# Overlapping successive embedding-row gathers on the GpSimd queue of the bilinear tower

A Trainium2 kernel in raw Bass, reviewed for correctness before it was run.

## The reference

~~~python
import numpy as np
import jax
import jax.numpy as jnp
def _softmax(x, axis=-1):
    return jax.nn.softmax(x, axis=axis)
def _gelu(x):
    return jax.nn.gelu(x, approximate=True)
def _silu(x):
    return jax.nn.silu(x)
def _sigmoid(x):
    return jax.nn.sigmoid(x)
def _layernorm(x, axis=-1, eps=1e-05):
    m = jnp.mean(x, axis=axis, keepdims=True)
    v = jnp.var(x, axis=axis, keepdims=True)
    return (x - m) / jnp.sqrt(v + eps)
def _scatter_add(tgt, idx, src, axis=0):
    return tgt.at[idx].add(src)
def _segment_sum(src, seg, n):
    return jax.ops.segment_sum(src, seg, n)
kernel_name = 'mk_dlrm_tower_d1_rec_r8_b513ad'
def setup_inputs(seed: int=0):
    np.random.seed(seed)
    _w = jnp.asarray
    def _rec_inputs():
        import jax
        import jax.numpy as jnp
        _tk = jax.random.key(seed)
        dense_ctx = jax.random.normal(jax.random.fold_in(_tk, 190), (2048, 16), jnp.float32)
        ids = jnp.stack([jax.random.randint(jax.random.fold_in(_tk, 200 + f), (2048,), 0, v, jnp.int32) for f, v in enumerate([125000, 125000, 125000, 1000, 1000, 1250, 1250, 12500, 1250, 12500, 1250, 1250, 1250, 1250, 1000, 1000, 12500, 12500, 12500, 1000, 1250, 1250, 12500, 1250, 1250, 1000, 12500, 1250, 1250, 1000, 1000, 1000, 1000, 1000, 1250, 1250, 1000, 1000, 1250, 1000])], axis=1)
        tbl_0 = 0.05 * jax.random.normal(jax.random.fold_in(_tk, 500 + 0), (125000, 64), jnp.float32)
        tbl_1 = 0.05 * jax.random.normal(jax.random.fold_in(_tk, 500 + 1), (125000, 64), jnp.float32)
        tbl_2 = 0.05 * jax.random.normal(jax.random.fold_in(_tk, 500 + 2), (125000, 64), jnp.float32)
        tbl_3 = 0.05 * jax.random.normal(jax.random.fold_in(_tk, 500 + 3), (1000, 64), jnp.float32)
        tbl_4 = 0.05 * jax.random.normal(jax.random.fold_in(_tk, 500 + 4), (1000, 64), jnp.float32)
        tbl_5 = 0.05 * jax.random.normal(jax.random.fold_in(_tk, 500 + 5), (1250, 64), jnp.float32)
        tbl_6 = 0.05 * jax.random.normal(jax.random.fold_in(_tk, 500 + 6), (1250, 64), jnp.float32)
        tbl_7 = 0.05 * jax.random.normal(jax.random.fold_in(_tk, 500 + 7), (12500, 64), jnp.float32)
        tbl_8 = 0.05 * jax.random.normal(jax.random.fold_in(_tk, 500 + 8), (1250, 64), jnp.float32)
        tbl_9 = 0.05 * jax.random.normal(jax.random.fold_in(_tk, 500 + 9), (12500, 64), jnp.float32)
        tbl_10 = 0.05 * jax.random.normal(jax.random.fold_in(_tk, 500 + 10), (1250, 64), jnp.float32)
        tbl_11 = 0.05 * jax.random.normal(jax.random.fold_in(_tk, 500 + 11), (1250, 64), jnp.float32)
        tbl_12 = 0.05 * jax.random.normal(jax.random.fold_in(_tk, 500 + 12), (1250, 64), jnp.float32)
        tbl_13 = 0.05 * jax.random.normal(jax.random.fold_in(_tk, 500 + 13), (1250, 64), jnp.float32)
        tbl_14 = 0.05 * jax.random.normal(jax.random.fold_in(_tk, 500 + 14), (1000, 64), jnp.float32)
        tbl_15 = 0.05 * jax.random.normal(jax.random.fold_in(_tk, 500 + 15), (1000, 64), jnp.float32)
        tbl_16 = 0.05 * jax.random.normal(jax.random.fold_in(_tk, 500 + 16), (12500, 64), jnp.float32)
        tbl_17 = 0.05 * jax.random.normal(jax.random.fold_in(_tk, 500 + 17), (12500, 64), jnp.float32)
        tbl_18 = 0.05 * jax.random.normal(jax.random.fold_in(_tk, 500 + 18), (12500, 64), jnp.float32)
        tbl_19 = 0.05 * jax.random.normal(jax.random.fold_in(_tk, 500 + 19), (1000, 64), jnp.float32)
        tbl_20 = 0.05 * jax.random.normal(jax.random.fold_in(_tk, 500 + 20), (1250, 64), jnp.float32)
        tbl_21 = 0.05 * jax.random.normal(jax.random.fold_in(_tk, 500 + 21), (1250, 64), jnp.float32)
        tbl_22 = 0.05 * jax.random.normal(jax.random.fold_in(_tk, 500 + 22), (12500, 64), jnp.float32)
        tbl_23 = 0.05 * jax.random.normal(jax.random.fold_in(_tk, 500 + 23), (1250, 64), jnp.float32)
        tbl_24 = 0.05 * jax.random.normal(jax.random.fold_in(_tk, 500 + 24), (1250, 64), jnp.float32)
        tbl_25 = 0.05 * jax.random.normal(jax.random.fold_in(_tk, 500 + 25), (1000, 64), jnp.float32)
        tbl_26 = 0.05 * jax.random.normal(jax.random.fold_in(_tk, 500 + 26), (12500, 64), jnp.float32)
        tbl_27 = 0.05 * jax.random.normal(jax.random.fold_in(_tk, 500 + 27), (1250, 64), jnp.float32)
        tbl_28 = 0.05 * jax.random.normal(jax.random.fold_in(_tk, 500 + 28), (1250, 64), jnp.float32)
        tbl_29 = 0.05 * jax.random.normal(jax.random.fold_in(_tk, 500 + 29), (1000, 64), jnp.float32)
        tbl_30 = 0.05 * jax.random.normal(jax.random.fold_in(_tk, 500 + 30), (1000, 64), jnp.float32)
        tbl_31 = 0.05 * jax.random.normal(jax.random.fold_in(_tk, 500 + 31), (1000, 64), jnp.float32)
        tbl_32 = 0.05 * jax.random.normal(jax.random.fold_in(_tk, 500 + 32), (1000, 64), jnp.float32)
        tbl_33 = 0.05 * jax.random.normal(jax.random.fold_in(_tk, 500 + 33), (1000, 64), jnp.float32)
        tbl_34 = 0.05 * jax.random.normal(jax.random.fold_in(_tk, 500 + 34), (1250, 64), jnp.float32)
        tbl_35 = 0.05 * jax.random.normal(jax.random.fold_in(_tk, 500 + 35), (1250, 64), jnp.float32)
        tbl_36 = 0.05 * jax.random.normal(jax.random.fold_in(_tk, 500 + 36), (1000, 64), jnp.float32)
        tbl_37 = 0.05 * jax.random.normal(jax.random.fold_in(_tk, 500 + 37), (1000, 64), jnp.float32)
        tbl_38 = 0.05 * jax.random.normal(jax.random.fold_in(_tk, 500 + 38), (1250, 64), jnp.float32)
        tbl_39 = 0.05 * jax.random.normal(jax.random.fold_in(_tk, 500 + 39), (1000, 64), jnp.float32)
        _rk = jax.random.fold_in(_tk, 7)
        W_top1 = 0.0354441 * jax.random.normal(jax.random.fold_in(_tk, 801), (796, 512), jnp.float32)
        W_top2 = 0.0441942 * jax.random.normal(jax.random.fold_in(_tk, 802), (512, 256), jnp.float32)
        W_top3 = 0.0625 * jax.random.normal(jax.random.fold_in(_tk, 803), (256, 1), jnp.float32)
        b_top1 = jnp.zeros((512,), jnp.float32)
        b_top2 = jnp.zeros((256,), jnp.float32)
        return (dense_ctx, ids, tbl_0, tbl_1, tbl_2, tbl_3, tbl_4, tbl_5, tbl_6, tbl_7, tbl_8, tbl_9, tbl_10, tbl_11, tbl_12, tbl_13, tbl_14, tbl_15, tbl_16, tbl_17, tbl_18, tbl_19, tbl_20, tbl_21, tbl_22, tbl_23, tbl_24, tbl_25, tbl_26, tbl_27, tbl_28, tbl_29, tbl_30, tbl_31, tbl_32, tbl_33, tbl_34, tbl_35, tbl_36, tbl_37, tbl_38, tbl_39, W_top1, b_top1, W_top2, b_top2, W_top3)
    dense_ctx, ids, tbl_0, tbl_1, tbl_2, tbl_3, tbl_4, tbl_5, tbl_6, tbl_7, tbl_8, tbl_9, tbl_10, tbl_11, tbl_12, tbl_13, tbl_14, tbl_15, tbl_16, tbl_17, tbl_18, tbl_19, tbl_20, tbl_21, tbl_22, tbl_23, tbl_24, tbl_25, tbl_26, tbl_27, tbl_28, tbl_29, tbl_30, tbl_31, tbl_32, tbl_33, tbl_34, tbl_35, tbl_36, tbl_37, tbl_38, tbl_39, W_top1, b_top1, W_top2, b_top2, W_top3 = _rec_inputs()
    def _L0_rec_setup():
        import jax, jax.numpy as jnp
        import numpy as np
        B, N, E = (1024, 40, 64)
        P = N * (N - 1) // 2
        def _pair_indices(n):
            row, col = ([], [])
            for i in range(n - 1):
                for j in range(i + 1, n):
                    row.append(i)
                    col.append(j)
            return (np.asarray(row), np.asarray(col))
        key = jax.random.key(seed)
        k1, k2 = jax.random.split(key)
        inputs = jax.random.normal(k1, (B, N, E), dtype=jnp.float32)
        std = float(np.sqrt(2.0 / (E + E)))
        param = jax.random.normal(k2, (E, P, E), dtype=jnp.float32) * std
        return {'inputs': inputs, 'param': param}
    _L0_rec_all = _L0_rec_setup()
    _L0_rec_in = {k: v for k, v in _L0_rec_all.items() if k in ('param',)}
    del _L0_rec_all
    return {'dense_ctx': dense_ctx, 'ids': ids, 'tbl_0': tbl_0, 'tbl_1': tbl_1, 'tbl_2': tbl_2, 'tbl_3': tbl_3, 'tbl_4': tbl_4, 'tbl_5': tbl_5, 'tbl_6': tbl_6, 'tbl_7': tbl_7, 'tbl_8': tbl_8, 'tbl_9': tbl_9, 'tbl_10': tbl_10, 'tbl_11': tbl_11, 'tbl_12': tbl_12, 'tbl_13': tbl_13, 'tbl_14': tbl_14, 'tbl_15': tbl_15, 'tbl_16': tbl_16, 'tbl_17': tbl_17, 'tbl_18': tbl_18, 'tbl_19': tbl_19, 'tbl_20': tbl_20, 'tbl_21': tbl_21, 'tbl_22': tbl_22, 'tbl_23': tbl_23, 'tbl_24': tbl_24, 'tbl_25': tbl_25, 'tbl_26': tbl_26, 'tbl_27': tbl_27, 'tbl_28': tbl_28, 'tbl_29': tbl_29, 'tbl_30': tbl_30, 'tbl_31': tbl_31, 'tbl_32': tbl_32, 'tbl_33': tbl_33, 'tbl_34': tbl_34, 'tbl_35': tbl_35, 'tbl_36': tbl_36, 'tbl_37': tbl_37, 'tbl_38': tbl_38, 'tbl_39': tbl_39, 'W_top1': W_top1, 'b_top1': b_top1, 'W_top2': W_top2, 'b_top2': b_top2, 'W_top3': W_top3, 'L0_rec_param': _L0_rec_in['param']}
def reference(dense_ctx, ids, tbl_0, tbl_1, tbl_2, tbl_3, tbl_4, tbl_5, tbl_6, tbl_7, tbl_8, tbl_9, tbl_10, tbl_11, tbl_12, tbl_13, tbl_14, tbl_15, tbl_16, tbl_17, tbl_18, tbl_19, tbl_20, tbl_21, tbl_22, tbl_23, tbl_24, tbl_25, tbl_26, tbl_27, tbl_28, tbl_29, tbl_30, tbl_31, tbl_32, tbl_33, tbl_34, tbl_35, tbl_36, tbl_37, tbl_38, tbl_39, W_top1, b_top1, W_top2, b_top2, W_top3, L0_rec_param):
    import jax
    import jax.numpy as jnp
    def _L0_rec_ref(inputs, param):
        import jax, jax.numpy as jnp
        import numpy as np
        B, N, E = (1024, 40, 64)
        P = N * (N - 1) // 2
        def _pair_indices(n):
            row, col = ([], [])
            for i in range(n - 1):
                for j in range(i + 1, n):
                    row.append(i)
                    col.append(j)
            return (np.asarray(row), np.asarray(col))
        n = inputs.shape[1]
        rowidx, colidx = _pair_indices(n)
        p = inputs[:, rowidx]
        q = inputs[:, colidx]
        out = jnp.einsum('bie,fie,bif->bi', p, param, q)
        return out[:, None, :]
    e = jnp.stack([tbl_0[ids[:, 0]], tbl_1[ids[:, 1]], tbl_2[ids[:, 2]], tbl_3[ids[:, 3]], tbl_4[ids[:, 4]], tbl_5[ids[:, 5]], tbl_6[ids[:, 6]], tbl_7[ids[:, 7]], tbl_8[ids[:, 8]], tbl_9[ids[:, 9]], tbl_10[ids[:, 10]], tbl_11[ids[:, 11]], tbl_12[ids[:, 12]], tbl_13[ids[:, 13]], tbl_14[ids[:, 14]], tbl_15[ids[:, 15]], tbl_16[ids[:, 16]], tbl_17[ids[:, 17]], tbl_18[ids[:, 18]], tbl_19[ids[:, 19]], tbl_20[ids[:, 20]], tbl_21[ids[:, 21]], tbl_22[ids[:, 22]], tbl_23[ids[:, 23]], tbl_24[ids[:, 24]], tbl_25[ids[:, 25]], tbl_26[ids[:, 26]], tbl_27[ids[:, 27]], tbl_28[ids[:, 28]], tbl_29[ids[:, 29]], tbl_30[ids[:, 30]], tbl_31[ids[:, 31]], tbl_32[ids[:, 32]], tbl_33[ids[:, 33]], tbl_34[ids[:, 34]], tbl_35[ids[:, 35]], tbl_36[ids[:, 36]], tbl_37[ids[:, 37]], tbl_38[ids[:, 38]], tbl_39[ids[:, 39]]], axis=1)
    z = _L0_rec_ref(e, L0_rec_param)
    z = z.reshape(z.shape[0], -1)
    h = jnp.concatenate([z, dense_ctx], axis=1)
    h = jnp.maximum(h @ W_top1 + b_top1, 0.0)
    h = jnp.maximum(h @ W_top2 + b_top2, 0.0)
    y = h @ W_top3
    return y
_drawn_inputs = setup_inputs
def setup_inputs(seed=0):
    import zlib
    import numpy as np
    out = dict(_drawn_inputs(seed))
    spreads = {'b_top1': (0.0, 0.1), 'b_top2': (0.0, 0.1)}
    factors = {}
    for name, (base, spread) in spreads.items():
        noise = np.random.default_rng([zlib.crc32(name.encode()), seed]).standard_normal(out[name].shape)
        drawn = base * np.exp(spread * noise) if base else spread * noise
        out[name] = jnp.asarray(drawn.astype(out[name].dtype))
    for name, factor in factors.items():
        out[name] = (out[name] * factor).astype(out[name].dtype)
    return out
~~~

## The kernel before

This version passed the check below.

~~~python
from contextlib import ExitStack
import concourse.bass as bass
from concourse import mybir
F32 = mybir.dt.float32
I32 = mybir.dt.int32
ALU = mybir.AluOpType
ACT = mybir.ActivationFunctionType
AX = mybir.AxisListType
P = 128
E = 64
FIELDS = 40
BATCH = 2048
DENSE = 16
H1, H2 = 512, 256
TILES = FIELDS // 2
NB = 512
CHUNKS = BATCH // NB
BT = NB // P
FIXED = 4
UNITS = [(m, k) for m in range(TILES) for k in range(FIXED if m >= FIXED else 0, m + m % 2)]
NU = len(UNITS)
BLOCKS = [(u, jj) for u, (m, k) in enumerate(UNITS) for jj in ((0, 1) if k < m else (0,))]
NBLK = len(BLOCKS)
BLOCKS_OF = [[b for b, (v, _) in enumerate(BLOCKS) if v == u] for u in range(NU)]
WIDES = [(m, t) for m in range(FIXED, TILES) for t in range(BT)]
NW = len(WIDES)
WIDE_PAIRS = 4 * FIXED
ALL_TILES = CHUNKS * TILES
IDX = FIELDS * BT
PIECE = 12
W_SLOTS = 3
G_SLOTS = 6
RING = 7
PROD_SLOTS = 12
WIDE_SLOTS = 4
REDUCE_LAG = 4
COLS = 4
SUMS = 2 * COLS
GROUPS = -(-NBLK // SUMS)
GROUP_FIRST = [min(SUMS * g, NBLK) for g in range(GROUPS + 1)]
Z_FIRST = [0, 7, 13, 19, 25, GROUPS]
ZS = len(Z_FIRST) - 1
HALVES = WIDE_PAIRS * (TILES - FIXED) // P
ZT = ZS + HALVES
Z_SLOTS = ZT + 3
DENSE_TILE = 3
DENSE_AT = (24, 56)
DENSE_PART = 8
ONE_HOT = (4, 5, 6, 7)
SMALL = (3, 4, 14, 15, 19, 25, 29, 30)
OTHERS = [f for f in range(FIELDS) if f not in SMALL]
FIELD_AT = OTHERS[:2 * ONE_HOT[0]] + list(SMALL) + OTHERS[2 * ONE_HOT[0]:]
HOT_P, HOT_J, HOT_SPLIT = 125, 8, 112
HOT_AT = {0: (4, 5, 6), 2: (7,)}
FIRST_TILES = [4, 5, 6, 7, 0, 1, 2, 3]
KH1, KH2 = H1 // P, H2 // P
STEPS = KH1 + KH2 + 1
TILE_AT = [-23, -14, -14, -1, -1, 8, 8, 8, 20, 20, 29, 37, 56, 66, 75, 75, 112, 112, 150, 171]
STEP_AT = [33, 50, 90, 103, 126, 137, 165]
TURN_LAG = 14
GROUP_LAG = [8, 7, 6, 5, 7, 5, 3, 6, 5, 5, 5, 6, 6, 6, 5, 5, 4, 4, 4, 5, 4, 5, 4, 5, 4, 5, 5, 5, 4, 4, 4, 3, 5]
BEHIND_LAST = 8
def pair(i, j):
    return i * FIELDS - i * (i + 1) // 2 + j - i - 1
def order(c):
    units = [("unit", u) for u in range(NU)]
    wides = [("wide", v) for v in range(NW)]
    head = sum(m < FIXED for m, _ in UNITS)
    if c > 0:
        items = units[:head]
        spread = NU - head - BEHIND_LAST
        for v in range(NW - 1):
            items += [wides[v]] + units[head + spread * v // (NW - 1):head + spread * (v + 1) // (NW - 1)]
        return items + [wides[-1]] + units[head + spread:]
    hot = [item for item in units if UNITS[item[1]][0] in ONE_HOT]
    items = hot + units[:head]
    for m in range(FIXED, TILES):
        row = [item for item in units if UNITS[item[1]][0] == m and item not in hot]
        for t in range(BT):
            items += [wides[(m - FIXED) * BT + t]] + row[len(row) * t // BT:len(row) * (t + 1) // BT]
    return items
ORDERS = [order(c) for c in range(CHUNKS)]
ITEMS = [(c, kind, i) for c in range(CHUNKS) for kind, i in ORDERS[c]]
NI = NU + NW
ALL_ITEMS = len(ITEMS)
PLACE = {item: n for n, item in enumerate(ITEMS)}
def row_of(item):
    _, kind, i = item
    return UNITS[i][0] if kind == "unit" else WIDES[i][0]
FIRST_OF = {}
for _n, _item in enumerate(ITEMS):
    FIRST_OF.setdefault((_item[0], row_of(_item)), _n)
def weight_plan():
    columns, place, pieces, at = [], {}, [], {}
    for c in range(CHUNKS):
        first = True
        for kind, i in ORDERS[c]:
            if kind == "wide" and WIDES[i][1] > 0:
                place[c, kind, i] = place[c, kind, i - 1]
                pieces[place[c, kind, i][0]][2] = PLACE[c, kind, i]
                continue
            size = 1 if kind == "unit" else FIXED
            if first or pieces[-1][1] + size > PIECE:
                if first and c > 1:
                    start = NU + FIXED * (TILES - FIXED)
                else:
                    start = len(columns)
                if not first and c > 1:
                    start = pieces[-1][0] + pieces[-1][1]
                pieces.append([start, 0, 0])
                first = False
            piece = pieces[-1]
            place[c, kind, i] = len(pieces) - 1, piece[1]
            if c < 2:
                m = row_of((c, kind, i))
                columns += [(m, UNITS[i][1])] if kind == "unit" else [(m, k) for k in range(FIXED)]
            piece[1] += size
            piece[2] = max(piece[2], PLACE[c, kind, i])
    return columns, place, pieces
COLUMNS, WEIGHT_PLACE, PIECES = weight_plan()
MLP_BEHIND = 2 * W_SLOTS
IDX_BEHIND = {c: 2 + W_SLOTS + min(WEIGHT_PLACE[c - 1, kind, i][0] for kind, i in ORDERS[c - 1]) for c in range(2, CHUNKS)}
def through(n):
    return 2 * (n + 1)
def unit_place(c, u):
    first = [v for v in range(NU) if UNITS[v][0] in ONE_HOT] if c == 0 else []
    return first.index(u) if u in first else u + sum(v > u for v in first)
UNIT_ORDER = [sorted(range(NU), key=lambda u: unit_place(c, u)) for c in range(CHUNKS)]
UNIT_PLACE = [[UNIT_ORDER[c].index(u) for u in range(NU)] for c in range(CHUNKS)]
BLOCK_ORDER = [[b for u in UNIT_ORDER[c] for b in BLOCKS_OF[u]] for c in range(CHUNKS)]
def z_tile_of(g):
    return max(t for t in range(ZS) if Z_FIRST[t] <= g)
def group_of(b):
    return max(g for g in range(GROUPS) if GROUP_FIRST[g] <= b)
def z_row(b):
    t = z_tile_of(group_of(b))
    v = b - GROUP_FIRST[Z_FIRST[t]]
    return t, 32 * (v % COLS) + 2 * (v // COLS)
def pairs_of(b):
    u, jj = BLOCKS[b]
    m, k = UNITS[u]
    if k < m:
        return [(2 * k + f, 2 * m + jj) for f in range(2)]
    return [(2 * m - 2, 2 * m - 1), (2 * m, 2 * m + 1)]
def prep_at(tile):
    c, m = divmod(tile, TILES)
    if c == 0:
        first = FIRST_OF[0, 5 if m == 4 else max(m, 1)]
        return first if m <= ONE_HOT[-1] else first - m
    return c * NI + TILE_AT[m]
def group_at(group):
    c, g = divmod(group, GROUPS)
    return last_of_group(group) + GROUP_LAG[g]
def last_of_group(group):
    c, g = divmod(group, GROUPS)
    return PLACE[c, "unit", BLOCKS[BLOCK_ORDER[c][GROUP_FIRST[g + 1] - 1]][0]]
def groups_with(c, place):
    return c * GROUPS + group_of(BLOCK_ORDER[c].index(BLOCKS_OF[UNIT_ORDER[c][place]][-1])) + 1
def turn_at(half):
    c, h = divmod(half, HALVES)
    return PLACE[c, "wide", NW // HALVES * (h + 1) - 1] + TURN_LAG
def reduced_by_vector(c, v):
    m, t = WIDES[v]
    return c == 0 and (t == 3 and m < 12 or t == 1 and m < 8)
def fixed_slot(c):
    return c % 2 * FIXED
def slot_of(tile):
    c, m = divmod(tile, TILES)
    if m < FIXED:
        return fixed_slot(c) + m, c // 2 + 1
    n = c * (TILES - FIXED) + m - FIXED - len(ONE_HOT)
    return 2 * FIXED + n % G_SLOTS, n // G_SLOTS + 1
def last_reader(c, m):
    return max(PLACE[c, kind, i] for kind, i in ORDERS[c]
               if (m in UNITS[i] or UNITS[i] == (m + 1, m + 1) if kind == "unit" else m == WIDES[i][0]))
TILE_ORDER = FIRST_TILES + list(range(len(FIRST_TILES), ALL_TILES))
T_NUMBER = {tile: n for n, tile in enumerate(TILE_ORDER)}
GATHERED = [tile for tile in range(ALL_TILES) if tile not in ONE_HOT]
TILES_AT = {}
for _t in TILE_ORDER:
    TILES_AT.setdefault(prep_at(_t), []).append(_t)
STEPS_AT = {(_c + 1) * NI + STEP_AT[_s]: (_c, _s) for _c in range(CHUNKS - 1) for _s in range(STEPS)}
HALVES_ALL = CHUNKS * HALVES
TURNS_AT = {turn_at(_h): _h for _h in range(HALVES_ALL)}
Z_ORDER = [item for _, item in sorted(
    [(group_at(c * GROUPS + Z_FIRST[t + 1] - 1) + 0.5, (c, t)) for c in range(CHUNKS) for t in range(ZS)]
    + [(turn_at(h), (h // HALVES, ZS + h % HALVES)) for h in range(HALVES_ALL)])]
Z_NUMBER = {item: n for n, item in enumerate(Z_ORDER)}
def z_all(c):
    return max(Z_NUMBER[c, t] for t in range(ZT)) + 1
def bank_plan():
    takers = []
    for n in range(ALL_ITEMS):
        takers += [("tile", t) for t in TILES_AT.get(n, ())]
        if n in STEPS_AT:
            c, s = STEPS_AT[n]
            takers.append(("step", c * STEPS + s))
        if n in TURNS_AT:
            takers.append(("turn", TURNS_AT[n]))
        takers += [("item", n)] * 2
    takers.append(("step", (CHUNKS - 1) * STEPS))
    takers += [("turn", h) for h in range(HALVES_ALL) if turn_at(h) >= ALL_ITEMS]
    takers += [("step", (CHUNKS - 1) * STEPS + s) for s in range(1, STEPS)]
    banks, before, owner = {}, {}, [None] * RING
    for i, taker in enumerate(takers):
        banks.setdefault(taker, []).append(i % RING)
        before.setdefault(taker, []).append(owner[i % RING])
        owner[i % RING] = taker
    return banks, before
BANKS, BEFORE = bank_plan()
def tiles_of(item):
    c, kind, i = item
    if kind == "wide":
        return [*range(FIXED), WIDES[i][0]]
    m, k = UNITS[i]
    return [m, k] if k < m else [m, m - 1]
def tile_waits():
    waits, most = {}, 0
    for n, item in enumerate(ITEMS):
        need = max(T_NUMBER[item[0] * TILES + m] for m in tiles_of(item)) + 1
        if need > most:
            waits[n] = most = need
    return waits
TILE_WAITS = tile_waits()
def bilinear_tower(nc, tables, idx, hot_ids, dense_t, weights, w1z, b1c, w2p, b2c, w3c, out):
    with ExitStack() as ctx:
        def sb(name, shape, dt=F32):
            return ctx.enter_context(nc.sbuf_tensor(name, shape, dt))
        def ps(name, shape):
            return ctx.enter_context(nc.psum_tensor(name, shape, F32))
        def sem(name):
            return ctx.enter_context(nc.semaphore(name))
        idx_now = sb("idx_now", [P, 2, IDX], I32)
        rows = sb("rows", [P, 2 * FIXED + G_SLOTS, BT, 2 * E])
        e_t = sb("e_t", [P, TILES, NB])
        w = sb("w", [P, W_SLOTS, PIECE * P])
        prod = sb("prod", [P, PROD_SLOTS, 2, NB])
        wide_prod = sb("wide_prod", [P, WIDE_SLOTS, 2, NB])
        z_b = sb("z_b", [P, HALVES, BT, P])
        z_t = sb("z_t", [P, Z_SLOTS, NB])
        w1 = sb("w1", [P, ZT * H1])
        w2 = sb("w2", [P, KH1, H2])
        w3 = sb("w3", [P, KH2])
        b1 = sb("b1", [P, KH1])
        b2 = sb("b2", [P, KH2])
        h1 = sb("h1", [P, KH1, NB])
        h2 = sb("h2", [P, KH2, NB])
        ident = sb("ident", [P, P])
        strip = sb("strip", [P, 62])
        first_row = sb("first_row", [P, 1], I32)
        first_row_f = sb("first_row_f", [P, 1])
        y = h1[0:1, 0, :]
        hot_table = [z_t[0:HOT_P, q, :] for q in range(len(SMALL))]
        hot_idx = [(h1[:, q, :] if q < KH1 else h2[:, q - KH1, :] if q < KH1 + KH2
                    else z_t[:, q + len(SMALL) - KH1 - KH2, :]).bitcast(I32) for q in range(len(SMALL))]
        hot = [wide_prod[0:HOT_P, q // 2, q % 2, :] for q in range(2 * WIDE_SLOTS)]
        ring = ps("ring", [P, RING, NB])
        z_ps = ps("z_ps", [P, NB])
        consts = sem("consts")
        strip_written = sem("strip_written")
        idx_in = sem("idx_in")
        mlp_in = sem("mlp_in")
        gathered = [sem(f"gathered{i}") for i in range(2 * FIXED + G_SLOTS)]
        w_in = [sem(f"w_in{i}") for i in range(W_SLOTS)]
        dense_in = sem("dense_in")
        hot_in = [sem(f"hot_in{i}") for i in range(len(ONE_HOT))]
        hot_ready = sem("hot_ready")
        hot_used = sem("hot_used")
        rows_known = sem("rows_known")
        transposed = sem("transposed")
        e_ready = sem("e_ready")
        t_ready = sem("t_ready")
        t_free = sem("t_free")
        summed = sem("summed")
        reduced_s = sem("reduced_s")
        reduced_v = sem("reduced_v")
        turned = sem("turned")
        z_copied = sem("z_copied")
        step_ps = sem("step_ps")
        step_done = sem("step_done")
        y_out = sem("y_out")
        block = ctx.enter_context(nc.Block())
        def wait_reduced(engine, wides):
            by_vector = sum(reduced_by_vector(*divmod(v, NW)) for v in range(wides))
            if by_vector:
                engine.wait_ge(reduced_v, by_vector)
            if wides > by_vector:
                engine.wait_ge(reduced_s, wides - by_vector)
        @block.sync
        def _(sp):
            def load(piece):
                slot = piece % W_SLOTS
                start, n, _ = PIECES[piece]
                sp.dma_start(w[:, slot, :n * P], weights[:, start * P:(start + n) * P]).then_inc(w_in[slot], 16)
            def load_idx(c):
                sp.dma_start(idx_now[:, c % 2, :], idx[:, c * IDX:c * IDX + IDX]).then_inc(idx_in, 16)
            def load_tables(i):
                for h in range(2):
                    table = tables[2 * ONE_HOT[i] + h].rearrange("(p j) e -> p (j e)", j=HOT_J)
                    for part in (slice(0, HOT_SPLIT), slice(HOT_SPLIT, HOT_P)):
                        sp.dma_start(z_t[part, 2 * i + h, :], table[part, :]).then_inc(hot_in[i], 16)
            load_idx(0)
            for i in range(2):
                load_tables(i)
            load(0)
            for i in range(2, len(ONE_HOT)):
                load_tables(i)
            sp.wait_ge(transposed, T_NUMBER[0] + 1)
            load_idx(1)
            for piece in range(1, W_SLOTS):
                load(piece)
            for piece in range(W_SLOTS, len(PIECES)):
                sp.wait_ge(t_ready, through(PIECES[piece - W_SLOTS][2]))
                load(piece)
                if piece == MLP_BEHIND:
                    for dst, src in ((b1[:, :], b1c), (b2[:, :], b2c), (w3[:, :], w3c), (w2[:, :, :], w2p),
                                     (w1[:, :], w1z)):
                        sp.dma_start(dst, src).then_inc(mlp_in, 16)
                for c in range(2, CHUNKS):
                    if piece == IDX_BEHIND[c]:
                        sp.wait_ge(transposed, (c - 1) * TILES)
                        load_idx(c)
        @block.gpsimd
        def _(pool):
            nc.gpsimd.memset(ident[:, :], 0.0).then_inc(consts, 1)
            pool.wait_ge(consts, 1)
            nc.gpsimd.affine_select(out=ident[:, :], in_=ident[:, :], compare_op=ALU.not_equal, fill=1.0,
                                    base=0, pattern=[[-1, P]], channel_multiplier=1).then_inc(consts, 1)
            nc.gpsimd.iota(first_row[:, :], [[1, 1]], base=0, channel_multiplier=HOT_J).then_inc(rows_known, 1)
            pool.wait_ge(idx_in, 16)
            for tile in GATHERED:
                c, m = divmod(tile, TILES)
                slot, use = slot_of(tile)
                if c > 0 and m == 0:
                    pool.wait_ge(idx_in, 16 * (c + 1))
                if m < FIXED and use > 1:
                    pool.wait_ge(t_free, through(PLACE[c - 2, "wide", NW - 1]))
                elif use > 1:
                    last = max(t for t in GATHERED if t < tile and slot_of(t)[0] == slot)
                    pool.wait_ge(transposed, T_NUMBER[last] + 1)
                for f in range(2):
                    for t in range(BT):
                        col = (m * 2 + f) * BT + t
                        nc.gpsimd.indirect_dma_start(
                            out=rows[:, slot, t, E * f:E * f + E], out_offset=None, in_=tables[m * 2 + f],
                            in_offset=bass.IndirectOffsetOnAxis(ap=idx_now[:, c % 2, col:col + 1], axis=0),
                        ).then_inc(gathered[slot], 16)
                    if c > 0 or m > 0 or f > 0:
                        pool.wait_ge(gathered[slot], 16 * BT * (f + 1 + 2 * (use - 1)))
        @block.scalar
        def _(act):
            for i in range(len(ONE_HOT)):
                for h in range(2):
                    q = 2 * i + h
                    act.dma_start(hot_idx[q], hot_ids[q:q + 1, :].broadcast_to([P, NB])).then_inc(hot_in[i], 16)
            def prepare(tile):
                c, m = divmod(tile, TILES)
                act.wait_ge(transposed, T_NUMBER[tile] + 1)
                if c > 0:
                    act.wait_ge(t_free, through(last_reader(c - 1, m)))
                nc.scalar.activation(e_t[:, m, :], ring[:, BANKS["tile", tile][0], :], ACT.Copy).then_inc(e_ready, 1)
            def z_slot(c, t):
                number = Z_NUMBER[c, t]
                if number >= Z_SLOTS:
                    act.wait_ge(step_ps, Z_ORDER[number - Z_SLOTS][0] * STEPS + KH1)
                return number % Z_SLOTS
            def copy_z(c, t):
                slot = z_slot(c, t)
                act.wait_ge(summed, c * GROUPS + Z_FIRST[t + 1])
                nc.scalar.activation(z_t[:, slot, :], z_ps[:, :], ACT.Copy).then_inc(z_copied, 1)
                if t == DENSE_TILE:
                    act.wait_ge(z_copied, Z_NUMBER[c, t] + 1)
                    for part, row in enumerate(DENSE_AT):
                        act.dma_start(z_t[row:row + DENSE_PART, slot, :],
                                      dense_t[DENSE_PART * part:DENSE_PART * part + DENSE_PART,
                                              c * NB:c * NB + NB]).then_inc(dense_in, 16)
            def copy_half(half):
                c, h = divmod(half, HALVES)
                slot = z_slot(c, ZS + h)
                act.wait_ge(turned, half + 1)
                nc.scalar.activation(z_t[:, slot, :], ring[:, BANKS["turn", half][0], :],
                                     ACT.Copy).then_inc(z_copied, 1)
            def reduce(c, v):
                m, t = WIDES[v]
                h, first = divmod((m - FIXED) * WIDE_PAIRS, P)
                slot = (c * NW + v) % WIDE_SLOTS
                if v % (NW // HALVES) == 0 and c > 0:
                    act.wait_ge(turned, (c - 1) * HALVES + h + 1)
                act.wait_ge(t_free, through(PLACE[c, "wide", v]))
                for jj in range(2):
                    for i in range(2 * FIXED):
                        products = wide_prod[:, slot, jj, E * i:E * i + E]
                        col = first + 2 * FIXED * jj + i
                        last = nc.scalar.activation(products, products, ACT.Copy, accum_out=z_b[:, h, t, col:col + 1])
                last.then_inc(reduced_s, 1)
            def finish_step(c, s):
                src = ring[:, BANKS["step", c * STEPS + s][0], :]
                act.wait_ge(step_ps, c * STEPS + s + 1)
                if s < KH1:
                    if s == 0 and c > 0:
                        act.wait_ge(y_out, 16 * c)
                    nc.scalar.activation(h1[:, s, :], src, ACT.Relu, bias=b1[:, s:s + 1]).then_inc(step_done, 1)
                elif s < KH1 + KH2:
                    h = s - KH1
                    nc.scalar.activation(h2[:, h, :], src, ACT.Relu, bias=b2[:, h:h + 1]).then_inc(step_done, 1)
                else:
                    nc.scalar.activation(y, src[0:1, :], ACT.Copy).then_inc(step_done, 1)
                    act.wait_ge(step_done, (c + 1) * STEPS)
                    act.dma_start(out[:, c * NB:c * NB + NB], y).then_inc(y_out, 16)
            for n in range(ALL_ITEMS + max(GROUP_LAG) + 1):
                for tile in TILES_AT.get(n, ()):
                    prepare(tile)
                if n == NI:
                    act.wait_ge(mlp_in, 5 * 16)
                if n in STEPS_AT:
                    finish_step(*STEPS_AT[n])
                if n in TURNS_AT and n < ALL_ITEMS:
                    copy_half(TURNS_AT[n])
                for c, t in Z_ORDER:
                    if t < ZS and group_at(c * GROUPS + Z_FIRST[t + 1] - 1) == n:
                        copy_z(c, t)
                done = n - REDUCE_LAG
                if 0 <= done < ALL_ITEMS and ITEMS[done][1] == "wide":
                    c, _, v = ITEMS[done]
                    if not reduced_by_vector(c, v):
                        reduce(c, v)
            for half in range(HALVES_ALL):
                if turn_at(half) >= ALL_ITEMS:
                    copy_half(half)
            c = CHUNKS - 1
            for s in range(STEPS):
                finish_step(c, s)
            act.wait_ge(y_out, 16 * CHUNKS)
        @block.vector
        def _(dve):
            nc.vector.memset(strip[:, :], 0.0).then_inc(strip_written, 1)
            dve.wait_ge(strip_written, 1)
            nc.vector.memset(strip[0:E, 30:31], 1.0).then_inc(strip_written, 1)
            nc.vector.memset(strip[E:P, 31:32], 1.0).then_inc(strip_written, 1)
            def unit(n, c, u):
                m, k = UNITS[u]
                number = c * NU + UNIT_PLACE[c][u]
                if number >= PROD_SLOTS:
                    dve.wait_ge(summed, groups_with(*divmod(number - PROD_SLOTS, NU)))
                dst, banks = prod[:, number % PROD_SLOTS, :, :], BANKS["item", n]
                for j, bank in enumerate(banks):
                    dve.wait_ge(t_ready, 2 * n + j + 1)
                    if k == m:
                        half = slice(E * j, E * j + E)
                        nc.vector.tensor_tensor(dst[half, 0, :], ring[half, bank, :], e_t[half, m - 1 + j, :],
                                                ALU.mult).then_inc(t_free, 1)
                    else:
                        nc.vector.tensor_tensor(dst[:, j, :], ring[:, bank, :], e_t[:, k, :],
                                                ALU.mult).then_inc(t_free, 1)
            def wide(n, c, v):
                m, t = WIDES[v]
                number = c * NW + v
                if number >= WIDE_SLOTS:
                    wait_reduced(dve, number - WIDE_SLOTS + 1)
                dst = wide_prod[:, number % WIDE_SLOTS, :, :].rearrange("p j (k f) -> p j k f", k=FIXED)
                src = ring[:, :, :].rearrange("p b (k f) -> p b k f", k=FIXED)
                for j, bank in enumerate(BANKS["item", n]):
                    dve.wait_ge(t_ready, 2 * n + j + 1)
                    nc.vector.tensor_tensor(dst[:, j, :, :], src[:, bank, :, :],
                                            rows[:, fixed_slot(c):fixed_slot(c) + FIXED, t, :],
                                            ALU.mult).then_inc(t_free, 1)
            def reduce(n, c, v):
                m, t = WIDES[v]
                h, first = divmod((m - FIXED) * WIDE_PAIRS, P)
                if v % (NW // HALVES) < BT and c > 0:
                    dve.wait_ge(turned, (c - 1) * HALVES + h + 1)
                dve.wait_ge(t_free, through(n))
                nc.vector.tensor_reduce(z_b[:, h, t, first:first + WIDE_PAIRS],
                                        wide_prod[:, (c * NW + v) % WIDE_SLOTS, :, :].rearrange(
                                            "p j (i f) -> p (j i) f", f=E), AX.X, ALU.add).then_inc(reduced_v, 1)
            def one_hot(tile):
                i = ONE_HOT.index(tile)
                dve.wait_ge(hot_in[i], 6 * 16)
                for j in range(HOT_J):
                    for h in range(2):
                        number = (i * HOT_J + j) * 2 + h
                        if number >= len(hot):
                            before = number - len(hot)
                            if before % (2 * HOT_J) == 2 * HOT_J - 1:
                                dve.wait_ge(transposed, T_NUMBER[ONE_HOT[before // (2 * HOT_J)]] + 1)
                            else:
                                dve.wait_ge(hot_used, before + 1 - before // (2 * HOT_J))
                        nc.vector.tensor_scalar(hot[number % len(hot)], hot_idx[2 * i + h][0:HOT_P, :], first_row_f[0:HOT_P, :],
                                                float(j), ALU.subtract, ALU.is_equal).then_inc(hot_ready, 1)
            dve.wait_ge(rows_known, 1)
            nc.vector.tensor_copy(first_row_f[:, :], first_row[:, :]).then_inc(rows_known, 1)
            dve.wait_ge(rows_known, 2)
            for n, (c, kind, i) in enumerate(ITEMS):
                for tile in HOT_AT.get(n, ()):
                    one_hot(tile)
                if kind == "unit":
                    unit(n, c, i)
                else:
                    wide(n, c, i)
                if n > 0 and ITEMS[n - 1][1] == "wide" and reduced_by_vector(ITEMS[n - 1][0], ITEMS[n - 1][2]):
                    reduce(n - 1, ITEMS[n - 1][0], ITEMS[n - 1][2])
        @block.tensor
        def _(pe):
            pe.wait_ge(consts, 2)
            pe.wait_ge(strip_written, 3)
            def take_bank(taker, i=0):
                before, bank = BEFORE[taker][i], BANKS[taker][i]
                if before is not None:
                    kind, n = before
                    if kind == "turn":
                        pe.wait_ge(z_copied, Z_NUMBER[n // HALVES, ZS + n % HALVES] + 1)
                    elif kind == "item":
                        pe.wait_ge(t_free, 2 * n + BANKS[before].index(bank) + 1)
                    else:
                        pe.wait_ge(*{"tile": (e_ready, T_NUMBER.get(n, 0) + 1), "step": (step_done, n + 1)}[kind])
                return ring[:, bank, :]
            def look_up_tile(tile):
                i = ONE_HOT.index(tile)
                dst = take_bank(("tile", tile))
                pe.wait_ge(hot_in[i], 6 * 16)
                for j in range(HOT_J):
                    for h in range(2):
                        number = (i * HOT_J + j) * 2 + h
                        pe.wait_ge(hot_ready, number + 1)
                        last = nc.tensor.matmul(dst[E * h:E * h + E, :], hot_table[2 * i + h][:, E * j:E * j + E],
                                                hot[number % len(hot)], start=j == 0, stop=j == HOT_J - 1)
                        if (j, h) != (HOT_J - 1, 1):
                            last.then_inc(hot_used, 1)
                last.then_inc(transposed, 1)
            def transpose_tile(tile):
                slot, use = slot_of(tile)
                pe.wait_ge(gathered[slot], use * 2 * BT * 16)
                dst = take_bank(("tile", tile))
                for t in range(BT):
                    last = nc.tensor.transpose(dst[:, P * t:P * t + P], rows[:, slot, t, :], ident[:, :])
                last.then_inc(transposed, 1)
            def turn_half(half):
                wait_reduced(pe, (half + 1) * (NW // HALVES))
                dst = take_bank(("turn", half))
                for t in range(BT):
                    last = nc.tensor.transpose(dst[:, P * t:P * t + P], z_b[:, half % HALVES, t, :], ident[:, :])
                last.then_inc(turned, 1)
            def bilinear(n, c, kind, i):
                m = row_of((c, kind, i))
                if n in TILE_WAITS:
                    pe.wait_ge(e_ready, TILE_WAITS[n])
                piece, o = WEIGHT_PLACE[c, kind, i]
                slot = piece % W_SLOTS
                if o == 0:
                    pe.wait_ge(w_in[slot], 16 * (piece // W_SLOTS + 1))
                diagonal = kind == "unit" and UNITS[i][1] == m
                for b, jj in enumerate((1, 0) if diagonal else (0, 1)):
                    field = slice(E * jj, E * jj + E)
                    dst = take_bank(("item", n), b)
                    if kind == "unit":
                        nc.tensor.matmul(dst, w[field, slot, P * o:P * o + P],
                                         e_t[field, m - 1 if diagonal and b == 0 else m, :],
                                         start=True, stop=True).then_inc(t_ready, 1)
                    else:
                        t = WIDES[i][1]
                        nc.tensor.matmul(dst, e_t[field, m, P * t:P * t + P],
                                         w[field, slot, P * o:P * o + FIXED * P],
                                         start=True, stop=True).then_inc(t_ready, 1)
            def sum_group(group):
                c, g = divmod(group, GROUPS)
                t = z_tile_of(g)
                if g == Z_FIRST[t] and group > 0:
                    before = (c, t - 1) if t > 0 else (c - 1, ZS - 1)
                    pe.wait_ge(z_copied, Z_NUMBER[before] + 1)
                pe.wait_ge(t_free, through(last_of_group(group)))
                first, end = GROUP_FIRST[Z_FIRST[t]], GROUP_FIRST[Z_FIRST[t + 1]]
                for i in range(GROUP_FIRST[g], GROUP_FIRST[g + 1]):
                    b = BLOCK_ORDER[c][i]
                    u, jj = BLOCKS[b]
                    col, r = (b - first) % COLS, (b - first) // COLS
                    last = nc.tensor.matmul(z_ps[32 * col:32 * col + 32, :], strip[:, 30 - 2 * r:62 - 2 * r],
                                            prod[:, (c * NU + UNIT_PLACE[c][u]) % PROD_SLOTS, jj, :],
                                            start=i < first + COLS, stop=i + COLS >= end)
                last.then_inc(summed, 1)
            def layer1(c, h, t, dst, start, stop):
                return nc.tensor.matmul(dst, w1[:, t * H1 + P * h:t * H1 + P * h + P],
                                        z_t[:, Z_NUMBER[c, t] % Z_SLOTS, :], start=start, stop=stop)
            def layer2(h, k, dst):
                return nc.tensor.matmul(dst, w2[:, k, P * h:P * h + P], h1[:, k, :], start=k == 0, stop=k == KH1 - 1)
            def layer3(k, dst):
                return nc.tensor.matmul(dst, w3[:, k:k + 1], h2[:, k, :], start=k == 0, stop=k == KH2 - 1)
            def tower_step(c, s):
                dst = take_bank(("step", c * STEPS + s))
                if s < KH1:
                    if s == 0:
                        pe.wait_ge(mlp_in, 5 * 16)
                        pe.wait_ge(z_copied, z_all(c))
                        pe.wait_ge(dense_in, (c + 1) * 32)
                    for t in range(ZT):
                        last = layer1(c, s, t, dst, t == 0, t == ZT - 1)
                elif s < KH1 + KH2:
                    pe.wait_ge(step_done, c * STEPS + KH1)
                    for k in range(KH1):
                        last = layer2(s - KH1, k, dst)
                else:
                    pe.wait_ge(step_done, c * STEPS + KH1 + KH2)
                    for k in range(KH2):
                        last = layer3(k, dst[0:1, :])
                last.then_inc(step_ps, 1)
            group = 0
            for n, (c, kind, i) in enumerate(ITEMS):
                for tile in TILES_AT.get(n, ()):
                    if tile in ONE_HOT:
                        look_up_tile(tile)
                    else:
                        transpose_tile(tile)
                if n in STEPS_AT:
                    tower_step(*STEPS_AT[n])
                if n in TURNS_AT:
                    turn_half(TURNS_AT[n])
                bilinear(n, c, kind, i)
                while group < CHUNKS * GROUPS and group_at(group) <= n:
                    sum_group(group)
                    group += 1
            c = CHUNKS - 1
            early = sorted(range(ZT), key=lambda t: Z_NUMBER[c, t])
            late = [t for t in early if t == ZS - 1 or t >= ZS and turn_at(c * HALVES + t - ZS) >= ALL_ITEMS]
            early = [t for t in early if t not in late]
            first = take_bank(("step", c * STEPS))
            pe.wait_ge(z_copied, max(Z_NUMBER[c, t] for t in early) + 1)
            pe.wait_ge(dense_in, (c + 1) * 32)
            for t in early:
                layer1(c, 0, t, first, t == early[0], False)
            while group < CHUNKS * GROUPS:
                sum_group(group)
                group += 1
            for half in range(HALVES_ALL):
                if turn_at(half) >= ALL_ITEMS:
                    turn_half(half)
            banks = [first] + [take_bank(("step", c * STEPS + s)) for s in range(1, KH1)]
            for s in range(1, KH1):
                for t in early:
                    layer1(c, s, t, banks[s], t == early[0], False)
            pe.wait_ge(z_copied, z_all(c))
            for s in range(KH1):
                for t in late:
                    last = layer1(c, s, t, banks[s], False, t == late[-1])
                last.then_inc(step_ps, 1)
            banks = [take_bank(("step", c * STEPS + s)) for s in range(KH1, STEPS)]
            for k in range(KH1):
                pe.wait_ge(step_done, c * STEPS + k + 1)
                for h in range(KH2):
                    last = layer2(h, k, banks[h])
                    if k == KH1 - 1:
                        last.then_inc(step_ps, 1)
            for k in range(KH2):
                pe.wait_ge(step_done, c * STEPS + KH1 + k + 1)
                last = layer3(k, banks[KH2][0:1, :])
            last.then_inc(step_ps, 1)
def kernel(**inputs):
    import numpy as np
    import concourse.bacc as bacc
    from concourse.bass_utils import run_bass_kernel_spmd
    tables = [np.ascontiguousarray(inputs[f"tbl_{f}"]) for f in FIELD_AT]
    ids = np.asarray(inputs["ids"])[:, FIELD_AT]
    hot_ids = np.ascontiguousarray(ids[:NB, 2 * ONE_HOT[0]:2 * ONE_HOT[-1] + 2].T)
    ids = ids.reshape(CHUNKS, BT, P, FIELDS)
    idx = np.ascontiguousarray(ids.transpose(2, 0, 3, 1).reshape(P, CHUNKS * IDX))
    param = np.asarray(inputs["L0_rec_param"])
    def matrix(p, q):
        p, q = FIELD_AT[p], FIELD_AT[q]
        return param[:, pair(q, p)] if q < p else param[:, pair(p, q)].T
    def pair_at(p, q):
        return pair(*sorted((FIELD_AT[p], FIELD_AT[q])))
    weights = np.zeros((P, len(COLUMNS), 2, E), param.dtype)
    for n, (m, k) in enumerate(COLUMNS):
        if k < m:
            for jj in range(2):
                for f in range(2):
                    weights[E * jj:E * jj + E, n, f] = matrix(2 * m + jj, 2 * k + f)
        else:
            weights[E:P, n, 0] = matrix(2 * m - 1, 2 * m - 2)
            weights[:E, n, 1] = matrix(2 * m, 2 * m + 1)
    weights = weights.reshape(P, len(COLUMNS) * P)
    w_top1 = np.asarray(inputs["W_top1"])
    w1z = np.zeros((ZT, P, H1), w_top1.dtype)
    for b in range(NBLK):
        t, r = z_row(b)
        for f, (i, j) in enumerate(pairs_of(b)):
            w1z[t, r + f] = w_top1[pair_at(i, j)]
    for m in range(FIXED, TILES):
        for jj in range(2):
            for i in range(2 * FIXED):
                h, r = divmod((m - FIXED) * WIDE_PAIRS + 2 * FIXED * jj + i, P)
                w1z[ZS + h, r] = w_top1[pair_at(i, 2 * m + jj)]
    w_dense = w_top1[FIELDS * (FIELDS - 1) // 2:]
    for part, row in enumerate(DENSE_AT):
        w1z[DENSE_TILE, row:row + DENSE_PART] = w_dense[DENSE_PART * part:DENSE_PART * part + DENSE_PART]
    arrays = {
        "idx": idx,
        "hot_ids": hot_ids,
        "dense_t": np.ascontiguousarray(np.asarray(inputs["dense_ctx"]).T),
        "weights": weights,
        "w1z": np.ascontiguousarray(w1z.transpose(1, 0, 2).reshape(P, ZT * H1)),
        "b1c": np.ascontiguousarray(np.asarray(inputs["b_top1"]).reshape(H1 // P, P).T),
        "w2p": np.ascontiguousarray(np.asarray(inputs["W_top2"]).reshape(H1 // P, P, H2).transpose(1, 0, 2)),
        "b2c": np.ascontiguousarray(np.asarray(inputs["b_top2"]).reshape(H2 // P, P).T),
        "w3c": np.ascontiguousarray(np.asarray(inputs["W_top3"]).reshape(H2 // P, P).T),
    }
    nc = bacc.Bacc("TRN2", target_bir_lowering=False, num_devices=1)
    def dram(name, a):
        return nc.dram_tensor(name, a.shape, mybir.dt.from_np(a.dtype), kind="ExternalInput").ap()
    table_aps = [dram(f"tbl_{f}", a) for f, a in enumerate(tables)]
    aps = {name: dram(name, a) for name, a in arrays.items()}
    out = nc.dram_tensor("y_out_dram", (1, BATCH), F32, kind="ExternalOutput").ap()
    bilinear_tower(nc, table_aps, aps["idx"], aps["hot_ids"], aps["dense_t"], aps["weights"], aps["w1z"], aps["b1c"],
                   aps["w2p"], aps["b2c"], aps["w3c"], out)
    arrays.update({f"tbl_{f}": a for f, a in enumerate(tables)})
    r = run_bass_kernel_spmd(nc, [arrays], core_ids=[0])
    return r.results[0]["y_out_dram"].reshape(BATCH, 1)
~~~

## The change

The GpSimd block gathers embedding rows one field at a time, with four indirect DMAs per field, and used to wait for each field before issuing the next. The change keeps one field's gathers in flight while the next field's are issued. It remembers the semaphore and target of the last group in `under_way` and waits for that group only after the new one has been queued. At most eight gathers should be outstanding, so descriptor generation overlaps the transfers and the tiles reach TensorE sooner.

~~~diff
--- before.py
+++ after.py
@@ -327,8 +327,9 @@
             nc.gpsimd.affine_select(out=ident[:, :], in_=ident[:, :], compare_op=ALU.not_equal, fill=1.0,
                                     base=0, pattern=[[-1, P]], channel_multiplier=1).then_inc(consts, 1)
             nc.gpsimd.iota(first_row[:, :], [[1, 1]], base=0, channel_multiplier=HOT_J).then_inc(rows_known, 1)
             pool.wait_ge(idx_in, 16)
+            under_way = None
             for tile in GATHERED:
                 c, m = divmod(tile, TILES)
                 slot, use = slot_of(tile)
                 if c > 0 and m == 0:
@@ -344,10 +345,11 @@
                         nc.gpsimd.indirect_dma_start(
                             out=rows[:, slot, t, E * f:E * f + E], out_offset=None, in_=tables[m * 2 + f],
                             in_offset=bass.IndirectOffsetOnAxis(ap=idx_now[:, c % 2, col:col + 1], axis=0),
                         ).then_inc(gathered[slot], 16)
-                    if c > 0 or m > 0 or f > 0:
-                        pool.wait_ge(gathered[slot], 16 * BT * (f + 1 + 2 * (use - 1)))
+                    if under_way is not None:
+                        pool.wait_ge(*under_way)
+                    under_way = gathered[slot], 16 * BT * (f + 1 + 2 * (use - 1))
         @block.scalar
         def _(act):
             for i in range(len(ONE_HOT)):
                 for h in range(2):
~~~

## The check

The check is the build for the chip, then a run in the instruction-level simulator with its race detector on. The run must end, and the outputs must be finite and agree with the reference within bounds. The ways it can end:

A. it passes
B. a data race: two accesses to the same memory (SBUF, PSUM or DRAM) that nothing orders, a PSUM bank conflict among them
C. a semaphore race: a wait that different increments can meet, or an increment or clear that is not ordered with a wait and can change what the wait sees
D. deadlock or hang: instructions wait on each other for ever, whether the build finds the cycle, the simulator stops, or the run times out
E. NaN or inf turns up in an output or on the way
F. wrong values: finite, but they differ from the reference by more than the check allows
G. a read of memory that was never written or still holds another tile's data, or an access out of bounds
H. the build refuses the kernel: no space, an operand or instruction that the hardware rules do not allow, or a check of the builder such as low-precision accumulation
I. the chip stops the program with an error

## The review, before the run

Only the Pool block changes, so the questions are what its waits used to order and what they order now.

**Data in `rows`.** The gathers write `rows[:, slot, t, E*f:E*f+E]`, and no two DMAs of a tile overlap. TensorE reads a slot only after `pe.wait_ge(gathered[slot], use * 2 * BT * 16)`, which is the full 128 per use. A reused rotating slot still waits for `transposed` of its previous tile. The fixed slots still wait for `t_free` through the last wide item of chunk `c - 2`. None of these depended on the moved wait, so the data is safe.

**Index buffer `idx_now`.** `load_idx(c)` for `c >= 2` waits for `transposed >= (c-1)*TILES`. That covers every gather of chunk `c-2` through `gathered`, TensorE and `transposed`. Safe.

**Ring depth and progress.** Four gathers are issued, then four more, then the older four are awaited, so at most eight are outstanding. The old code already had eight in flight for tile 0, because it skipped the first wait. Every awaited group has already been issued, so no cycle arises. The last group is not awaited in Pool's loop, but TensorE awaits it.

**Semaphore `gathered[slot]`.** Both fields of one tile increment the same semaphore. Tile 0, slot 0, use 1 runs as follows:
- `f = 0`: four DMAs are issued, up to +64. `under_way` is None, then becomes `(gathered[0], 64)`.
- `f = 1`: four more DMAs are issued, up to +128. Only then does `pool.wait_ge(*under_way)` wait for 64.

At that wait, 128 counts are pending and half of them satisfy it. The 64 can come from the four `f = 0` gathers or from any mixture of the eight. Nothing orders the `f = 1` increments after the wait, because they were queued before it.

The Trainium skill's page on DMA bandwidth and descriptors says that each participating DMA engine posts its own +1. It also says that two in-flight DMAs sharing one semaphore let an early threshold pass before the first has landed. Queueing both on GpSimd does not order their completions.

On the second use of a slot the numbers are 192 against 256, with the same shape. The pattern occurs once in each of the 76 tiles in `GATHERED`.

In the old code, `f = 1` was issued only after the wait for `64 + 128*(use-1)` had passed. Its one skipped wait was followed by a wait for 128, the sum of everything issued. Each threshold therefore had one possible set of increments.

The rest of the kernel keeps that rule for DMA semaphores: `hot_in[i]` is awaited at 96, `mlp_in` at 80, and `w_in` has one semaphore per slot. The new `f = 0` wait is the first partial wait over DMAs in flight together.

**The other new wait.** The `f = 1` group, at target `128*use`, is awaited after the next tile's first four gathers. That next tile always uses another slot: 3 then 8, 13 then 4, 7 then 8. Only complete totals are awaited there. Safe.

**Effect on values.** The early wait only throttles Pool, and consumers use the full count, so the output would still be right. That does not close the matter, because the check runs a race detector, and a threshold that different increments can reach is what it should reject. The route to a pass is a detector that treats gathers on one GpSimd queue as completing in order.

**Numerics, shapes, dtypes, build rules.** Unchanged; the same instructions are issued with the same operands.

The least trusted place is `pool.wait_ge(*under_way)` on the `f = 1` trip, where `under_way` names the semaphore the four new gathers also increment.

Chances: A 17%, B 3%, C 75%, D 1%, E 0.5%, F 1%, G 1%, H 1%, I 0.5%.

Forecast: C

## The result

The version failed with a semaphore race.

~~~text
SemaphoreRace: Pool (I-248) waits for semaphore $104 gathered0 >= 64, which can be met by Pool (I-224) (incremented it to 16), Pool (I-227) (incremented it to 32), Pool (I-230) (incremented it to 48), Pool (I-233) (incremented it to 64) and also by Pool (I-236) (incremented it to 80), Pool (I-239) (incremented it to 96), Pool (I-242) (incremented it to 112), Pool (I-245) (incremented it to 128): on hardware the wait may pass after either.
~~~

## The repair

A later version passed the same check. Against the failing version:

~~~diff
--- before.py
+++ after.py
@@ -260,7 +260,7 @@
         strip_written = sem("strip_written")
         idx_in = sem("idx_in")
         mlp_in = sem("mlp_in")
-        gathered = [sem(f"gathered{i}") for i in range(2 * FIXED + G_SLOTS)]
+        gathered = [[sem(f"gathered{i}_{f}") for f in range(2)] for i in range(2 * FIXED + G_SLOTS)]
         w_in = [sem(f"w_in{i}") for i in range(W_SLOTS)]
         dense_in = sem("dense_in")
         hot_in = [sem(f"hot_in{i}") for i in range(len(ONE_HOT))]
@@ -345,10 +345,10 @@
                         nc.gpsimd.indirect_dma_start(
                             out=rows[:, slot, t, E * f:E * f + E], out_offset=None, in_=tables[m * 2 + f],
                             in_offset=bass.IndirectOffsetOnAxis(ap=idx_now[:, c % 2, col:col + 1], axis=0),
-                        ).then_inc(gathered[slot], 16)
+                        ).then_inc(gathered[slot][f], 16)
                     if under_way is not None:
                         pool.wait_ge(*under_way)
-                    under_way = gathered[slot], 16 * BT * (f + 1 + 2 * (use - 1))
+                    under_way = gathered[slot][f], 16 * BT * use
         @block.scalar
         def _(act):
             for i in range(len(ONE_HOT)):
@@ -531,7 +531,8 @@
                 last.then_inc(transposed, 1)
             def transpose_tile(tile):
                 slot, use = slot_of(tile)
-                pe.wait_ge(gathered[slot], use * 2 * BT * 16)
+                for f in range(2):
+                    pe.wait_ge(gathered[slot][f], use * BT * 16)
                 dst = take_bank(("tile", tile))
                 for t in range(BT):
                     last = nc.tensor.transpose(dst[:, P * t:P * t + P], rows[:, slot, t, :], ident[:, :])
~~~

## Why

**The fault.** Both fields of a tile increment one semaphore, through `.then_inc(gathered[slot], 16)`. The change moved the wait for field 0 to after field 1's gathers have been issued. Its target still stands for field 0 alone: `under_way = gathered[slot], 16 * BT * (f + 1 + 2 * (use - 1))`.

**The message, counted out.** The first entry of `GATHERED` is tile 0, with `c = 0` and `m = 0`. `slot_of(0)` gives slot 0, use 1.
- On `f = 0`, four gathers are issued, which add up to 64 on `gathered0`. `under_way` is None, so Pool does not wait, and then it becomes `(gathered[0], 64)`.
- On `f = 1`, four more gathers are issued on the same semaphore, which add up to 128.
- Only then does `pool.wait_ge(*under_way)` wait for 64.

The tool lists exactly these eight increments: I-224 to I-233 reach 64, and I-236 to I-245 reach 128. The waiting I-248 comes behind all of them. The target 64 on this semaphore belongs only to use 1, because the next use, tile 40, waits for 192.

Eight gathers are in flight and half of their total meets the wait. Nothing orders field 1's increments after it, so the count cannot say which gathers have finished.

Before the change, in every tile but tile 0, field 1 was issued only after field 0's target had been reached. Tile 0's first wait was skipped, and the next wait asked for 128, the whole of what had been issued. Each wait therefore asked for a complete total.

The same pattern recurs for every tile, at 192 of 256 on a second use. The message shows only the first occurrence.

**The repair.** It makes one semaphore per slot and field, `gathered = [[sem(f"gathered{i}_{f}") for f in range(2)] ...`. The increment becomes `.then_inc(gathered[slot][f], 16)` and the target becomes `16 * BT * use`. Tile 0's field 0 now waits for 64 on a semaphore that only its own four gathers have incremented. Field 1's increments go to another semaphore.

A later use of the slot cannot add to either semaphore early. Pool has already passed its own waits on that slot in program order. It also first waits for `transposed` or `t_free`, both of which lie behind TensorE's waits.

In `transpose_tile`, `pe.wait_ge(gathered[slot][f], use * BT * 16)` over both fields replaces the single wait for 128 per use. This follows from the split: two waits of 64 per use still cover all eight gathers. All three hunks belong to the repair, and none is unrelated.

The repair is a cure, because the wait now identifies the gathers it names. It keeps the overlap, since field 1 is still issued before field 0 is awaited. It also restores the depth. At field 0's wait the older four gathers must have finished before four more are issued, so at most eight are outstanding.

**Not settled.** The runs do not show whether the output of the failing version would have been right. They also show nothing about the time gained by the overlap.

## On a chip

Wrong data is not to be expected: by the code, TensorE reads a slot only at the full `use * 2 * BT * 16`, and a slot is refilled only after its readers. The early wait can really happen, since the Trainium skill's page on DMA bandwidth and descriptors says that each of the 16 engines posts its own +1 for a GpSimd DMA and that DMAs sharing a semaphore can meet a threshold early. Pool could then have up to twelve gathers unfinished instead of eight, and nothing shown says whether that depth does harm.

## The review in hindsight

The forecast was right, and the review named the exact wait, semaphore and numbers. The deciding step was to set the target against everything already issued on that semaphore: "At that wait, 128 counts are pending and half of them satisfy it." It then kept "the output would still be right" apart from what the race detector rejects, so harmless values did not lead it to a pass.

There is one flaw. It is in the reasoning. Under ring depth it says "the older four are awaited, so at most eight are outstanding". That takes the wait to identify the older four, which the next paragraph shows it does not.

If each of the eight gathers has posted 8 of its 16 counts, the semaphore reads 64 with none of them finished. Pool then issues the next tile's four gathers, and twelve are outstanding. The bound had to be worked out again after the semaphore finding.

## What to carry to other kernels

When a wait is moved behind the issue of further DMAs, list every increment already issued on that semaphore at the new place of the wait. If the total exceeds the target and nothing orders the excess increments after the counted ones or after the wait, the wait no longer says which DMA has finished, even when all of them sit on one queue. Give each group that is awaited separately while another is in flight its own semaphore, and move every consumer's wait to match. A bound on the number in flight that rests on such a wait is lost with it.
